# A change to a kernel

A Trainium2 kernel in raw Bass. Each change is traced through the code before it is run; then its result is given, and at the end why.

## The inputs

From the reference program:

~~~python
kernel_name = 'mk_rec_standalone_d1_rec_r8_2739f8'
_drawn_inputs = setup_inputs
def setup_inputs(seed: int=0):
    np.random.seed(seed)
    _w = jnp.asarray
    def _rec_inputs():
        import jax
        import jax.numpy as jnp
        _rk = jax.random.key(seed)
        r_diag_idx = jax.random.randint(jax.random.fold_in(_rk, 1), (2048, 32, 8), 0, 12500, jnp.int32)
        r_proc_idx = jax.random.randint(jax.random.fold_in(_rk, 2), (2048, 32, 8), 0, 12500, jnp.int32)
        return (r_diag_idx, r_proc_idx)
    r_diag_idx, r_proc_idx = _rec_inputs()
    def _L0_rec_setup():
        import jax, jax.numpy as jnp
        import numpy as np
        def _pool(embedding, idx):
            e = embedding[idx]
            return e.mean(axis=2).sum(axis=1)
        def _lstm(x, W_ih, W_hh, b_ih, b_hh):
            H = W_hh.shape[1]
            gx = x @ W_ih.T + (b_ih + b_hh)
            def step(carry, gx_t):
                h, c = carry
                gates = gx_t + h @ W_hh.T
                i, f, g, o = jnp.split(gates, 4)
                i, f, o = (jax.nn.sigmoid(i), jax.nn.sigmoid(f), jax.nn.sigmoid(o))
                g = jnp.tanh(g)
                c = f * c + i * g
                h = o * jnp.tanh(c)
                return ((h, c), h)
            h0 = jnp.zeros((H,), x.dtype)
            c0 = jnp.zeros((H,), x.dtype)
            _, hs = jax.lax.scan(step, (h0, c0), gx)
            return hs
        key = jax.random.key(seed)
        ks = jax.random.split(key, 12)
        T, A, B = (1024, 32, 8)
        V, D = (12500, 128)
        H1, H2, C = (512, 256, 100)
        s = 0.05
        return {'diag_idx': jax.random.randint(ks[0], (T, A, B), 0, V), 'proc_idx': jax.random.randint(ks[1], (T, A, B), 0, V), 'embedding': jax.random.normal(ks[2], (V, D), jnp.float32) * s, 'W_ih': jax.random.normal(ks[3], (4 * H1, 2 * D), jnp.float32) * s, 'W_hh': jax.random.normal(ks[4], (4 * H1, H1), jnp.float32) * s, 'b_ih': jax.random.normal(ks[5], (4 * H1,), jnp.float32) * s, 'b_hh': jax.random.normal(ks[6], (4 * H1,), jnp.float32) * s, 'W1': jax.random.normal(ks[7], (H2, H1), jnp.float32) * s, 'b1': jax.random.normal(ks[8], (H2,), jnp.float32) * s, 'W_out': jax.random.normal(ks[9], (C, H2), jnp.float32) * s, 'b_out': jax.random.normal(ks[10], (C,), jnp.float32) * s}
    _L0_rec_all = _L0_rec_setup()
    _L0_rec_in = {k: v for k, v in _L0_rec_all.items() if k in ('embedding', 'W_ih', 'W_hh', 'b_ih', 'b_hh', 'W1', 'b1', 'W_out', 'b_out')}
    del _L0_rec_all
    return {'r_diag_idx': r_diag_idx, 'r_proc_idx': r_proc_idx, 'L0_rec_embedding': _L0_rec_in['embedding'], 'L0_rec_W_ih': _L0_rec_in['W_ih'], 'L0_rec_W_hh': _L0_rec_in['W_hh'], 'L0_rec_b_ih': _L0_rec_in['b_ih'], 'L0_rec_b_hh': _L0_rec_in['b_hh'], 'L0_rec_W1': _L0_rec_in['W1'], 'L0_rec_b1': _L0_rec_in['b1'], 'L0_rec_W_out': _L0_rec_in['W_out'], 'L0_rec_b_out': _L0_rec_in['b_out']}
def setup_inputs(seed=0):
    import zlib
    import numpy as np
    out = dict(_drawn_inputs(seed))
    spreads = {}
    factors = {}
    for name, (base, spread) in spreads.items():
        noise = np.random.default_rng([zlib.crc32(name.encode()), seed]).standard_normal(out[name].shape)
        drawn = base * np.exp(spread * noise) if base else spread * noise
        out[name] = jnp.asarray(drawn.astype(out[name].dtype))
    for name, factor in factors.items():
        out[name] = (out[name] * factor).astype(out[name].dtype)
    return out
~~~

## The kernel

This version passes the check below. Parts that the changes do not touch are left out, as marked.

~~~python
from contextlib import ExitStack
import concourse.bass as bass
from concourse import mybir
ALU = mybir.AluOpType
ACT = mybir.ActivationFunctionType
AX = mybir.AxisListType
F32 = mybir.dt.float32
BF16 = mybir.dt.bfloat16
I32 = mybir.dt.int32
I16 = mybir.dt.int16
P = 128
T = 2048
V, D = 12500, 128
POOLED = 256
MEAN_OVER = 8
HALVES = POOLED // P
ROWS = 2 * T
LO = 128
# ... lines 19 to 28 stand in the diff
STAGED = 4
H = 512
G4 = 4 * H
KH = H // P
NJ = H // P
CH = 32
L = T // CH
WARM = 52
# ... lines 37 to 42 stand in the diff
    with ctx:
        def sb(name, shape, dt):
            return ctx.enter_context(nc.sbuf_tensor(name, shape, dt))
        def sem(name):
            return ctx.enter_context(nc.semaphore(name))
# ... lines 48 to 55 stand in the diff
        ramp = sb("ramp", [P, LO], I16)
        ramp32 = counts[:, 0:2 * LO].bitcast(I32)
        ident = sb("ident", [P, P], F32)
        shift = sb("shift", [P, P], F32)
# ... lines 60 to 65 stand in the diff
        def tpart(n, k):
            return tparts_v[:, k * THI:(k + 1) * THI, n, :]
        def cnt(buf):
            return counts[:, buf * HI * BLOCK:(buf + 1) * HI * BLOCK].rearrange("p (h r) -> p h r", r=BLOCK)
        UC = UNIT * HALVES
        def lo_codes(buf):
            at = buf * UC * CODE
            return codes[:, at:at + UC * LO].rearrange("p (c v) -> p c v", v=LO)
        def hi_codes(buf):
            at = buf * UC * CODE + UC * LO
            return codes[:, at:at + UC * HI].rearrange("p (c v) -> p c v", v=HI)
        SW = THI * D
        late_stage = counts[:, HI * BLOCK:HI * BLOCK + 2 * (TCHUNKS - STAGED) * SW].bitcast(F32)
        def stage(k):
            if k < STAGED:
                return whh[:, k * SW:(k + 1) * SW]
# ... lines 82 to 91 stand in the diff
        taken = [0]
# ... lines 93 to 106 stand in the diff
        agree_row = carve(1)
        redo = carve(1).bitcast(I32)
        w1_sb = carve(KH * H2).rearrange("p (k n) -> p k n", k=KH)
        wo_sb = carve(2 * C).rearrange("p (k n) -> p k n", k=2)
        b1_sb = carve(2)
        bo_sb = carve(C)
        h1 = [carve(2 * 512).rearrange("p (m n) -> p m n", m=2) for _ in range(2)]
        out_sb = carve(T // P * C).rearrange("p (n c) -> p n c", c=C)
# ... lines 115 to 133 stand in the diff
        rest1_done, rest2_done = sem("rest1_done"), sem("rest2_done")
        ones_set, ident_set, shift_set, biassel_set = (sem(x) for x in ("ones_set", "ident_set", "shift_set",
                                                                         "biassel_set"))
        ramp_ready = sem("ramp_ready")
        blank = sem("blank")
        whh_in, wih_in, bias_in, head_in = sem("whh_in"), sem("wih_in"), sem("bias_in"), sem("head_in")
# ... lines 140 to 146 stand in the diff
        compare = sem("compare")
        compare_step = sem("compare_step")
# ... lines 149 to 151 left out
        h1_full = sem("h1_full")
        h1_ready = sem("h1_ready")
# ... lines 154 to 163 stand in the diff
                self.o = sem(name + "_o")
                self.terms = sem(name + "_terms")
                self.c = sem(name + "_c")
                self.h = sem(name + "_h")
# ... lines 168 to 176 stand in the diff
        block = ctx.enter_context(nc.Block())
        @block.sync
        def _(sp):
            def load_raw(b, buf):
                sp.dma_start(raw[:, buf, :], raw_idx[b]).then_inc(raw_in[buf], 16)
            load_raw(0, 0)
            load_raw(1, 1)
            full = table[0:(HI - 1) * LO, :].rearrange("(h l) d -> l h d", l=LO)
            for k in range(TCHUNKS):
                if k < TCHUNKS - 1:
                    sp.dma_start(stage(k).rearrange("p (h d) -> p h d", d=D),
                                 full[:, k * THI:(k + 1) * THI, :]).then_inc(table_in[k], 16)
                else:
                    sp.dma_start(stage(k)[:, 0:(THI - 1) * D].rearrange("p (h d) -> p h d", d=D),
                                 full[:, k * THI:HI - 1, :]).then_inc(table_in[k], 16)
# ... lines 192 to 209 stand in the diff
            sp.dma_start(b1_sb, b1).then_inc(head_in, 16)
            sp.dma_start(bo_sb[0:1, :], b_out).then_inc(head_in, 16)
            out_v = out.rearrange("(n p) c -> p n c", p=P)
            for n in range(4):
                sp.wait_ge(y_out, 4 * n + 4)
                sp.dma_start(out_v[:, 4 * n:4 * n + 4, :], out_sb[:, 4 * n:4 * n + 4, :]).then_inc(stored, 16)
            sp.wait_ge(stored, 16 * 4)
# ... lines 217 to 238 stand in the diff
                        pe.wait_ge(low_done, hi // THI + 1)
                    mm = nc.tensor.matmul(ps[:, X_BANK + par, 0:3 * D], c[:, hi, :], parts(hi),
                                          start=(hi == 0), stop=(hi == HI - 1))
                if u == of - 1:
                    mm.then_inc(x_full, 1)
            def turn(b, par):
# ... lines 245 to 343 stand in the diff
            def hidden(n):
                for m in range(2):
# ... lines 346 to 348 left out
                    for k in range(KH):
                        mm = nc.tensor.matmul(ps[:, q % 4, :], w1_sb[:, k, m * P:(m + 1) * P],
                                              hs_flat[:, k, 512 * n:512 * n + 512],
                                              start=(k == 0), stop=(k == KH - 1))
                    mm.then_inc(h1_full, 1)
            def head(n):
                pe.wait_ge(h1_ready, 2 * n + 2)
                for t in range(4):
# ... lines 357 to 361 left out
                    for m in range(2):
                        mm = nc.tensor.matmul(o, h1[n % 2][:, m, P * t:P * t + P], wo_sb[:, m, :],
                                              start=False, stop=(m == 1))
                    mm.then_inc(y_full, 1)
# ... lines 366 to 371 left out
        def _(act):
            def split(step):
                if step < TCHUNKS:
                    act.wait_ge(table_in[step], 32 if step == TCHUNKS - 1 else 16)
                    nc.scalar.activation(tpart(0, step), stage_v(step), ACT.Copy).then_inc(top_done, 1)
                if 0 <= step - 1 < TCHUNKS:
                    act.wait_ge(rest1_done, step)
                    nc.scalar.activation(tpart(1, step - 1), stage_v(step - 1), ACT.Copy).then_inc(mid_done, 1)
# ... lines 380 to 431 stand in the diff
                with redo_needed(act, 1):
                    with act.Fori(1, CH - 1) as n:
                        run(again, n * L)
                act.nop()
            act.wait_ge(head_in, 64)
            for n in range(4):
                if n >= 2:
                    act.wait_ge(y_full, 4 * (n - 1))
                for m in range(2):
                    q = 2 * n + m
                    act.wait_ge(h1_full, q + 1)
                    nc.scalar.activation(h1[n % 2][:, m, :], ps[:, q % 4, :], ACT.Relu,
                                         bias=b1_sb[:, m:m + 1]).then_inc(h1_ready, 1)
        @block.vector
        def _(dve):
            nc.vector.memset(biassel[:, :], 0.0).then_inc(biassel_zero, 1)
            dve.wait_ge(biassel_zero, 1)
            for q in range(3):
                last = nc.vector.memset(biassel[32 * q:32 * q + 2, :], 1.0)
            last.then_inc(biassel_set, 1)
# ... lines 452 to 454 left out
            def decode(b, buf):
                dve.wait_ge(raw_in[buf], 16 * b + 16)
                low16 = raw[:, buf, :].bitcast(I16).rearrange("p (c e) -> p c e", e=2)[:, :, 0:1]\
                    .to_broadcast([P, BLOCK * HALVES, 2])
                nc.vector.tensor_scalar(lo2[:, :, :], low16, LO - 1, None, ALU.bitwise_and).then_inc(decoded, 1)
                nc.vector.tensor_scalar(hi2[:, :, :], low16, 7, None, ALU.logical_shift_right).then_inc(decoded, 1)
            def one_hot(codes_v, n, pairs, u):
# ... lines 462 to 522 stand in the diff
                nc.vector.tensor_copy(start, ps[:, S_BANK, 0:2 * P]).then_inc(done, 1)
            def vote(n):
                dve.wait_ge(seam2, n + 1)
                nc.vector.tensor_tensor(diff, ps[:, S_BANK, 0:2 * P], start, ALU.subtract).then_inc(compare_step, 1)
                dve.wait_ge(compare_step, 3 * n + 1)
                nc.vector.tensor_tensor(sq, diff, diff, ALU.mult).then_inc(compare_step, 1)
                dve.wait_ge(compare_step, 3 * n + 2)
                nc.vector.tensor_scalar(agree, sq, TOL * TOL, None, ALU.is_le).then_inc(compare_step, 1)
# ... lines 531 to 541 stand in the diff
            with redo_needed(dve, 0):
                dve.wait_ge(main.kept, L + 2)
# ... lines 544 to 546 left out
                with redo_needed(dve, 1):
                    with dve.Fori(1, CH - 1) as n:
                        dve.wait_ge(again.kept, n * L + 2)
# ... lines 550 to 553 left out
            for y in range(T // P):
                dve.wait_ge(y_full, y + 1)
                nc.vector.tensor_copy(out_sb[:, y, :], ps[:, 4 + y % 2, 0:C]).then_inc(y_out, 1)
        @block.gpsimd
        def _(pool):
            nc.gpsimd.iota(ramp32, pattern=[[1, LO]], base=0, channel_multiplier=0).then_inc(ramp_ready, 1)
            nc.gpsimd.memset(stage(TCHUNKS - 1)[:, (THI - 1) * D:THI * D], 0.0).then_inc(tail_zero, 1)
# ... lines 561 to 564 left out
            nc.gpsimd.affine_select(out=ident[:, :], in_=ident[:, :], compare_op=ALU.not_equal, fill=1.0,
                                    base=0, pattern=[[-1, P]], channel_multiplier=1).then_inc(ident_set, 1)
            nc.gpsimd.affine_select(out=shift[:, :], in_=shift[:, :], compare_op=ALU.not_equal, fill=1.0,
                                    base=1, pattern=[[-1, P]], channel_multiplier=1).then_inc(blank, 1)
            pool.wait_ge(blank, 3)
            nc.gpsimd.memset(shift[:, :].rearrange("p (j c) -> p j c", c=CH)[:, :, 0:1], 0.0).then_inc(shift_set, 1)
            def rest(n, k, wait, done):
                pool.wait_ge(wait, k + 1)
                nc.gpsimd.tensor_tensor(stage_v(k), stage_v(k), tpart(n, k), ALU.subtract).then_inc(done, 1)
# ... lines 574 to 578 left out
            def sum_parts(b, par):
                pool.wait_ge(x_out, b + 1)
                top, mid, low = (xparts[:, par, n * D:(n + 1) * D] for n in range(3))
                nc.gpsimd.tensor_tensor(mid, mid, low, ALU.add).then_inc(x_half, 1)
                pool.wait_ge(x_half, b + 1)
                nc.gpsimd.tensor_tensor(top, top, mid, ALU.add).then_inc(x_summed, 1)
# ... lines 585 to 594 stand in the diff
                                          hT[1 - par].rearrange("p (k c) -> p k c", k=KH).unsqueeze(3))\
                        .then_inc(r.kept, 1)
            def keep_last(r, l, par):
                if r.keep:
                    h = hT[1 - par].rearrange("p (k c) -> p k c", k=KH).unsqueeze(3)
# ... lines 600 to 618 stand in the diff
                run(again, 0)
                with redo_needed(pool, 1):
                    with pool.Fori(1, CH - 1) as n:
                        run(again, n * L)
                pool.nop()
def kernel(r_diag_idx, r_proc_idx, L0_rec_embedding, L0_rec_W_ih, L0_rec_W_hh, L0_rec_b_ih, L0_rec_b_hh,
           L0_rec_W1, L0_rec_b1, L0_rec_W_out, L0_rec_b_out):
    import numpy as np
    import concourse.bacc as bacc
# ... lines 628 to 634 stand in the diff
    def tall(w):
        n = w.shape[0]
        return w.reshape(n, -1, P).transpose(2, 1, 0).reshape(P, -1)
# ... lines 638 to 657 left out
~~~

## The check

Each version is built for the chip and then run in the instruction-level simulator with its race detector on. The run must end, and the outputs must be finite and agree with the reference within bounds. A version can fail by a data race, a semaphore race, a deadlock, NaN or inf, wrong values, a read of memory that it has not written, or a refusal by the build. The simulator fills memory that was never written with NaN and refuses most reads of bytes that still belong to an earlier tile.

## Change 1, to the kernel above

~~~diff
--- before.py
+++ after.py
@@ -19,10 +19,8 @@
 HI = -(-V // LO)
 BLOCK = 128
 BLOCKS = ROWS // BLOCK
-UNIT = 16
+UNIT = 8
 UNITS = BLOCK // UNIT
-GROUP = 8
-GROUPS = BLOCK // GROUP
 CODE = LO + HI
 TCHUNKS = 7
 THI = HI // TCHUNKS
@@ -37,6 +35,9 @@
 TOL = 2.0 ** -19
 H2 = 256
 C = 100
+FIRST = L - WARM
+WARM_BLOCKS = WARM // 2
+HALF = UNITS // 2
 GIF, OUTG = (0, 0, 384), (1, 384, 128)
 def lstm_kernel(nc, raw_idx, table, w_ih, w_hh, b_ih, b_hh, w1, b1, w_out, b_out, out):
     ctx = ExitStack()
@@ -48,8 +49,9 @@
         tparts = sb("tparts", [P, 3 * HI * D], BF16)
         counts = sb("counts", [P, 2 * HI * BLOCK], BF16)
         codes = sb("codes", [P, 2 * UNIT * HALVES * CODE], BF16)
-        xT = sb("xT", [P, ROWS], F32)
         whh = sb("whh", [P, KH * G4], F32)
+        wih_sb = sb("wih", [P, 2 * G4], F32)
+        bias3 = sb("bias3", [P, G4], BF16)
         raw = sb("raw", [P, 2, BLOCK * HALVES], I32)
         lo2 = sb("lo2", [P, BLOCK * HALVES, 2], I16)
         hi2 = sb("hi2", [P, BLOCK * HALVES, 2], I16)
@@ -60,6 +62,8 @@
         biassel = sb("biassel", [P, CH], BF16)
         ones = sb("ones", [P, P], F32)
         xparts = sb("xparts", [P, 2, 3 * D], F32)
+        xT_new = sb("xT_new", [P, 2, BLOCK], F32)
+        xT_old = sb("xT_old", [P, 2, BLOCK], F32)
         tparts_v = tparts[:, :].rearrange("p (h n d) -> p h n d", n=3, d=D)
         def parts(hi):
             return tparts[:, hi * 3 * D:(hi + 1) * 3 * D]
@@ -82,10 +86,8 @@
             return late_stage[:, (k - STAGED) * SW:(k - STAGED + 1) * SW]
         def stage_v(k):
             return stage(k).rearrange("p (h d) -> p h d", d=D)
-        late = codes[:, :].bitcast(F32)
-        wih = late[:, 0:2 * G4].rearrange("p (k n) -> p k n", k=2)
-        bias = late[:, 2 * G4:3 * G4]
-        bias3 = codes[:, 6 * G4:7 * G4]
+        bias = whh[:, 0:G4]
+        wih = wih_sb[:, :].rearrange("p (k n) -> p k n", k=2)
         hs = counts[:, 0:2 * KH * T].bitcast(F32).rearrange("p (k c l) -> p k c l", k=KH, c=CH)
         hs_flat = counts[:, 0:2 * KH * T].bitcast(F32).rearrange("p (k t) -> p k t", k=KH)
         rest = tparts[:, :].bitcast(F32)
@@ -93,14 +95,15 @@
         def carve(n):
             taken[0] += n
             return rest[:, taken[0] - n:taken[0]]
-        gc = carve(2 * P)
-        sig_if = carve(2 * P)
-        products = carve(2 * P)
+        def tile(name, n):
+            return sb(name, [P, n], F32)[:, :]
+        gc = tile("gc", 2 * P)
+        sig_if = tile("sig_if", 2 * P)
+        products = tile("products", 2 * P)
         tanh_g, c_now = gc[:, 0:P], gc[:, P:2 * P]
-        sig_o, tanh_c, h_now = (carve(P) for _ in range(3))
-        hT = [carve(P) for _ in range(2)]
-        xs = [carve(2 * CH).rearrange("p (s c) -> p s c", s=2) for _ in range(2)]
-        start = carve(2 * P)
+        sig_o, tanh_c, h_now = (tile(name, P) for name in ("sig_o", "tanh_c", "h_now"))
+        hT = [tile(f"hT{i}", P) for i in range(2)]
+        start = tile("start", 2 * P)
         diff = carve(2 * P)
         sq = carve(2 * P)
         agree = carve(2 * P)
@@ -115,19 +118,28 @@
         whh_v = whh[:, :].rearrange("p (k n) -> p k n", k=KH)
         ps = ctx.enter_context(nc.psum_tensor("ps", [P, 8, 512], F32))
         X_BANK = 4
-        XT_BANK = 6
-        T_BANK, S_BANK = 6, 7
+        T_BANK = 6
+        S_BANK = 7
+        def xT_ps(par):
+            return ps[:, T_BANK, par * BLOCK:(par + 1) * BLOCK]
+        hT_ps = ps[:, T_BANK, 2 * P:3 * P]
+        def early(par):
+            return lambda rows, s: ps[rows, S_BANK, 0:3 * P] if s == 0 else ps[rows, X_BANK + par, 3 * P:4 * P]
+        def later(par):
+            return lambda rows, s: ps[rows, 2 * par + s, 0:(3 * P if s == 0 else P)]
+        EVERY = slice(0, P)
         raw_in = [sem(f"raw_in{i}") for i in range(2)]
         decoded = sem("decoded")
         codes_ready = sem("codes_ready")
-        group_full = sem("group_full")
-        group_out = sem("group_out")
+        counts_full = sem("counts_full")
+        counts_out = sem("counts_out")
         x_full = sem("x_full")
         x_out = sem("x_out")
         x_half = sem("x_half")
         x_summed = sem("x_summed")
         xT_full = sem("xT_full")
         xT_out = sem("xT_out")
+        xT_kept = [sem(f"xT_kept{i}") for i in range(2)]
         table_in = [sem(f"table_in{k}") for k in range(TCHUNKS)]
         tail_zero = sem("tail_zero")
         top_done, mid_done, low_done = sem("top_done"), sem("mid_done"), sem("low_done")
@@ -140,7 +152,7 @@
         bias_zero = sem("bias_zero")
         biassel_zero = sem("biassel_zero")
         bias_split = sem("bias_split")
-        zero_state = sem("zero_state")
+        warm_c_zero = sem("warm_c_zero")
         seam1 = sem("seam1")
         seam1_set = sem("seam1_set")
         seam2 = sem("seam2")
@@ -154,10 +166,11 @@
         y_full = sem("y_full")
         y_out = sem("y_out")
         stored = sem("stored")
+        x_dram = nc.dram_tensor("x_dram", (BLOCKS, P, BLOCK), F32, kind="Internal").ap()
         class Run:
-            def __init__(self, name, first, steps, keep):
-                self.first, self.steps, self.keep = first, steps, keep
-                self.xs_ready = sem(name + "_xs_ready")
+            def __init__(self, name, keep):
+                self.keep = keep
+                self.x_in = [sem(f"{name}_x_in{i}") for i in range(2)]
                 self.full = [sem(f"{name}_full{s}") for s in range(2)]
                 self.gif = sem(name + "_gif")
                 self.tc = sem(name + "_tc")
@@ -168,9 +181,9 @@
                 self.turned = sem(name + "_turned")
                 self.hT = sem(name + "_hT")
                 self.kept = sem(name + "_kept")
-        warm = Run("warm", L - WARM, WARM, False)
-        main = Run("main", 0, L, True)
-        again = Run("again", 0, L, True)
+        warm = Run("warm", False)
+        main = Run("main", True)
+        again = Run("again", True)
         def redo_needed(eng, n):
             eng.wait_ge(redo_set, n + 1)
             return eng.If(eng.value_load(redo[0:1, 0:1], min_val=0, max_val=1) > 0)
@@ -192,18 +205,48 @@
                     sp.wait_ge(tail_zero, 1)
                     sp.dma_start(stage(k)[0:V - (HI - 1) * LO, (THI - 1) * D:THI * D],
                                  table[(HI - 1) * LO:V, :]).then_inc(table_in[k], 16)
-            with sp.Fori(0, BLOCKS // 2 - 1) as i:
-                for buf in range(2):
-                    sp.wait_ge(decoded, i * 4 + 2 * buf + 2)
-                    load_raw(2 * i + buf + 2, buf)
-            sp.wait_ge(low_done, TCHUNKS)
-            sp.dma_start(whh[:, :], w_hh).then_inc(whh_in, 16)
-            sp.wait_ge(group_full, BLOCKS * GROUPS)
-            sp.dma_start(late[:, 0:2 * G4], w_ih).then_inc(wih_in, 16)
+            sp.dma_start(wih_sb[:, :], w_ih).then_inc(wih_in, 16)
             sp.wait_ge(bias_zero, 1)
             for q in range(3):
                 sp.dma_start(bias[32 * q:32 * q + 1, :], b_ih).then_inc(bias_in, 16)
                 sp.dma_start(bias[32 * q + 1:32 * q + 2, :], b_hh).then_inc(bias_in, 16)
+            def next_raw(b, buf):
+                sp.wait_ge(decoded, 2 * b + 2)
+                load_raw(b + 2, buf)
+            def keep_x(b, par, slot):
+                sp.wait_ge(xT_out, b + 1)
+                sp.dma_start(x_dram[slot], xT_new[:, par, :]).then_inc(xT_kept[par], 16)
+            for b in range(3):
+                next_raw(b, b % 2)
+                if b == 2:
+                    sp.wait_ge(bias_split, 5)
+                    sp.dma_start(whh[:, :], w_hh).then_inc(whh_in, 16)
+                    keep_x(0, 0, FIRST // 2)
+            with sp.Fori(0, WARM_BLOCKS // 2 - 1) as i:
+                for e in range(2):
+                    next_raw(2 * i + e + 3, 1 - e)
+                    keep_x(2 * i + e + 1, 1 - e, 2 * i + e + 1 + FIRST // 2)
+            for b in range(WARM_BLOCKS + 1, BLOCKS + 2):
+                if b + 2 < BLOCKS:
+                    next_raw(b, b % 2)
+                keep_x(b - 2, b % 2, (b - 2 + FIRST // 2) % (BLOCKS))
+            def run(r, base):
+                for m in range(2):
+                    sp.dma_start(xT_old[:, m, :], x_dram[m]).then_inc(r.x_in[m], 16)
+                with sp.Fori(1, L // 4) as i:
+                    for m in range(2):
+                        sp.wait_ge(r.full[1], base + 4 * i + 2 * m - 2)
+                        sp.dma_start(xT_old[:, m, :], x_dram[2 * i + m]).then_inc(r.x_in[m], 16)
+            for par in range(2):
+                sp.wait_ge(xT_kept[par], 16 * (BLOCKS // 2))
+            run(main, 0)
+            with redo_needed(sp, 0):
+                run(again, 0)
+                with redo_needed(sp, 1):
+                    with sp.Fori(1, CH - 1) as n:
+                        sp.wait_ge(again.full[1], n * L)
+                        run(again, n * L)
+                sp.nop()
             sp.wait_ge(x_full, BLOCKS)
             sp.dma_start(w1_sb, w1.rearrange("p (k n) -> p k n", k=KH)).then_inc(head_in, 16)
             sp.dma_start(wo_sb, w_out.rearrange("p (k n) -> p k n", k=2)).then_inc(head_in, 16)
@@ -217,22 +260,20 @@
         @block.tensor
         def _(pe):
             def histogram(b, u, first_block=False):
-                buf = u % 2
-                lo, hi = lo_codes(buf), hi_codes(buf)
+                lo, hi = lo_codes(u % 2), hi_codes(u % 2)
                 pe.wait_ge(codes_ready, b * UNITS + u + 1)
-                for g in range(UNIT // GROUP):
-                    if not (first_block and u == 0):
-                        pe.wait_ge(group_out, b * GROUPS + 2 * u + g - 1)
-                    for r in range(GROUP):
-                        at = HI * (r % 4)
-                        for half in range(HALVES):
-                            col = (g * GROUP + r) * HALVES + half
-                            mm = nc.tensor.matmul(ps[:, 2 * g + r // 4, at:at + HI], lo[:, col, :], hi[:, col, :],
-                                                  start=(half == 0), stop=(half == HALVES - 1))
-                    mm.then_inc(group_full, 1)
+                if not (first_block and u < 2):
+                    pe.wait_ge(counts_out, b * UNITS + u - 1)
+                for r in range(UNIT):
+                    at = HI * (r % 4)
+                    for half in range(HALVES):
+                        col = r * HALVES + half
+                        mm = nc.tensor.matmul(ps[:, 2 * (u % 2) + r // 4, at:at + HI], lo[:, col, :], hi[:, col, :],
+                                              start=(half == 0), stop=(half == HALVES - 1))
+                mm.then_inc(counts_full, 1)
             def pool_slice(b, par, u, of, table_waits=False):
                 if u == 0:
-                    pe.wait_ge(group_out, b * GROUPS + GROUPS)
+                    pe.wait_ge(counts_out, b * UNITS + UNITS)
                 c = cnt(par)
                 for hi in range(HI * u // of, HI * (u + 1) // of):
                     if table_waits and (hi % THI == 0 or hi == HI * u // of):
@@ -245,99 +286,130 @@
                 pe.wait_ge(x_summed, b + 1)
                 nc.tensor.transpose(ps[:, XT_BANK, par * BLOCK:(par + 1) * BLOCK], xparts[:, par, 0:D],
                                     ident[:, :]).then_inc(xT_full, 1)
-            for u in range(UNITS):
-                histogram(0, u, first_block=True)
-            pe.wait_ge(ident_set, 1)
-            for u in range(UNITS):
-                histogram(1, u)
-                pool_slice(0, 0, u, UNITS, table_waits=True)
-            with pe.Fori(0, BLOCKS // 2 - 1) as i:
-                for par in range(2):
-                    for u in range(UNITS):
-                        histogram(2 * i + par + 2, u)
-                        pool_slice(2 * i + par + 1, 1 - par, u, UNITS)
-                        if u == 2:
-                            turn(2 * i + par, par)
-            pool_slice(BLOCKS - 1, 1, 0, 2)
-            turn(BLOCKS - 2, 0)
-            pool_slice(BLOCKS - 1, 1, 1, 2)
-            turn(BLOCKS - 1, 1)
             def quad(j):
                 return slice(CH * j, CH * j + CH)
-            def bias_part(par, seg):
+            def bias_part(place, seg):
                 s, c0, n = seg
                 for j in range(NJ):
-                    nc.tensor.matmul(ps[quad(j), 2 * par + s, 0:n], biassel[:, :],
+                    nc.tensor.matmul(place(quad(j), s), biassel[:, :],
                                      bias3[:, j * 512 + c0:j * 512 + c0 + n], start=True, stop=False)
-            def x_part(par, seg):
+            def x_part(place, seg, x, ks=(0, 1)):
                 s, c0, n = seg
-                for k in range(2):
+                for k in ks:
                     for j in range(NJ):
-                        nc.tensor.matmul(ps[quad(j), 2 * par + s, 0:n], xs[par][:, k, :],
+                        nc.tensor.matmul(place(quad(j), s), x[:, CH * k:CH * k + CH],
                                          wih[:, k, j * 512 + c0:j * 512 + c0 + n], start=False, stop=False)
-            def h_part(r, par, seg):
+            def h_part(r, place, seg, par):
                 s, c0, n = seg
                 for k in range(KH):
                     for j in range(NJ):
-                        mm = nc.tensor.matmul(ps[quad(j), 2 * par + s, 0:n], hT[par][:, CH * k:CH * k + CH],
+                        mm = nc.tensor.matmul(place(quad(j), s), hT[par][:, CH * k:CH * k + CH],
                                               whh_v[:, k, j * 512 + c0:j * 512 + c0 + n],
                                               start=False, stop=(k == KH - 1))
                 mm.then_inc(r.full[s], 1)
-            def step(r, s, par, more):
-                h_part(r, par, GIF)
-                h_part(r, par, OUTG)
-                if more:
-                    bias_part(1 - par, OUTG)
-                    bias_part(1 - par, GIF)
-                    pe.wait_ge(r.xs_ready, s + 2)
-                    x_part(1 - par, OUTG)
+            def turn_h(r, s):
                 pe.wait_ge(r.h, s + 1)
-                nc.tensor.transpose(ps[:, T_BANK, 0:P], h_now, ident[:, :]).then_inc(r.turned, 1)
-                if more:
-                    x_part(1 - par, GIF)
+                nc.tensor.transpose(hT_ps, h_now, ident[:, :]).then_inc(r.turned, 1)
+            def turn_x(b, par):
+                pe.wait_ge(x_summed, b + 1)
+                nc.tensor.transpose(xT_ps(par), xparts[:, par, 0:D], ident[:, :]).then_inc(xT_full, 1)
+            def beside(u, b, par):
+                v, place = u % HALF, early(1 - par)
+                half = u // HALF
+                s = 2 * b + half
+                x = xT_new[:, par, half * 2 * CH:(half + 1) * 2 * CH]
+                if v == 0:
+                    bias_part(place, OUTG)
+                    bias_part(place, GIF)
+                    pe.wait_ge(xT_out, b + 1)
+                    x_part(place, OUTG, x)
+                    x_part(place, GIF, x)
+                if v == 2:
+                    pe.wait_ge(warm.hT, s + 1)
+                    h_part(warm, place, GIF, half)
+                if v == 3:
+                    h_part(warm, place, OUTG, half)
+                if v == 6:
+                    turn_h(warm, s)
+            def body(b, par, table_waits=False, pool=True, turn=True, steps=True):
+                for u in range(UNITS):
+                    histogram(b, u, first_block=not pool)
+                    if pool:
+                        pool_slice(b - 1, 1 - par, u, UNITS, table_waits)
+                    if turn and u == 3:
+                        turn_x(b - 2, par)
+                    if steps:
+                        beside(u, b - 3, 1 - par)
+            body(0, 0, pool=False, turn=False, steps=False)
+            pe.wait_ge(ident_set, 1)
+            body(1, 1, table_waits=True, turn=False, steps=False)
+            body(2, 0, steps=False)
+            pe.wait_ge(wih_in, 16)
+            pe.wait_ge(whh_in, 16)
+            pe.wait_ge(bias_split, 5)
+            pe.wait_ge(biassel_set, 1)
+            with pe.Fori(0, WARM_BLOCKS // 2) as i:
+                for e in range(2):
+                    body(2 * i + e + 3, 1 - e)
+            for b in range(WARM_BLOCKS + 3, BLOCKS):
+                body(b, b % 2, steps=False)
+            pool_slice(BLOCKS - 1, 1, 0, 2)
+            turn_x(BLOCKS - 2, 0)
+            pool_slice(BLOCKS - 1, 1, 1, 2)
+            turn_x(BLOCKS - 1, 1)
+            def step(r, s, q, more):
+                par = q % 2
+                h_part(r, later(par), GIF, par)
+                h_part(r, later(par), OUTG, par)
+                if more is not None:
+                    place = later(1 - par)
+                    n = (q + 1) % 4
+                    x = xT_old[:, n // 2, n % 2 * 2 * CH:(n % 2 + 1) * 2 * CH]
+                    bias_part(place, OUTG)
+                    bias_part(place, GIF)
+                    if n % 2 == 0:
+                        pe.wait_ge(r.x_in[n // 2], more)
+                    x_part(place, OUTG, x)
+                    x_part(place, GIF, x, (0,))
+                turn_h(r, s)
+                if more is not None:
+                    x_part(place, GIF, x, (1,))
                     pe.wait_ge(r.hT, s + 1)
-            def run(r, base, begin):
-                bias_part(0, OUTG)
-                bias_part(0, GIF)
-                pe.wait_ge(r.xs_ready, base + 1)
-                x_part(0, OUTG)
-                x_part(0, GIF)
+            def run(r, base, turns, begin):
+                bias_part(later(0), OUTG)
+                bias_part(later(0), GIF)
+                pe.wait_ge(r.x_in[0], turns + 16)
+                x_part(later(0), OUTG, xT_old[:, 0, 0:2 * CH])
+                x_part(later(0), GIF, xT_old[:, 0, 0:2 * CH])
                 begin()
-                with pe.Fori(0, r.steps // 2 - 1) as i:
-                    for par in range(2):
-                        step(r, base + 2 * i + par, par, True)
-                for par in range(2):
-                    step(r, base + r.steps - 2 + par, par, par == 0)
+                with pe.Fori(0, L // 4 - 1) as i:
+                    for q in range(4):
+                        step(r, base + 4 * i + q, q, turns + 16 * i + (32 if q == 3 else 16))
+                for q in range(4):
+                    step(r, base + L - 4 + q, q, turns + 4 * L if q < 3 else None)
             def seam(done):
                 nc.tensor.matmul(ps[:, S_BANK, 0:P], shift[:, :], c_now, start=True, stop=True)
                 nc.tensor.matmul(ps[:, S_BANK, P:2 * P], h_now, shift[:, :], start=True, stop=True).then_inc(done, 1)
-            def begin_warm():
-                pe.wait_ge(zero_state, 2)
-                pe.wait_ge(whh_in, 16)
-            pe.wait_ge(wih_in, 16)
-            pe.wait_ge(bias_split, 5)
-            pe.wait_ge(biassel_set, 1)
             pe.wait_ge(shift_set, 1)
-            run(warm, 0, begin_warm)
             seam(seam1)
-            run(main, 0, lambda: pe.wait_ge(seam1_set, 1))
+            run(main, 0, 0, lambda: pe.wait_ge(seam1_set, 1))
             def vote(n):
                 seam(seam2)
                 pe.wait_ge(compare, n + 1)
-                nc.tensor.matmul(ps[0:1, T_BANK, 0:1], agree_row, ones[:, 0:1], start=True, stop=True)\
+                nc.tensor.matmul(ps[0:1, S_BANK, 2 * P:2 * P + 1], agree_row, ones[:, 0:1], start=True, stop=True)\
                     .then_inc(agree_sum, 1)
             vote(0)
             pe.wait_ge(main.kept, L + 2)
             with redo_needed(pe, 0):
                 pe.wait_ge(restarted, 1)
-                run(again, 0, lambda: None)
+                run(again, 0, 0, lambda: None)
                 vote(1)
                 pe.wait_ge(again.kept, L + 2)
                 with redo_needed(pe, 1):
                     with pe.Fori(1, CH - 1) as n:
                         seam(seam2)
                         pe.wait_ge(restarted, n + 1)
-                        run(again, n * L, lambda: None)
+                        run(again, n * L, n * 4 * L, lambda: None)
                     pe.wait_ge(again.kept, (CH - 1) * L + 2)
                 pe.nop()
             pe.wait_ge(head_in, 64)
@@ -380,52 +452,72 @@
                 if 0 <= step - 2 < TCHUNKS:
                     act.wait_ge(rest2_done, step - 1)
                     nc.scalar.activation(tpart(2, step - 2), stage_v(step - 2), ACT.Copy).then_inc(low_done, 1)
-            def counts_out(b, par, g):
-                act.wait_ge(group_full, b * GROUPS + g + 1)
+            def take_counts(b, par, g):
+                act.wait_ge(counts_full, b * UNITS + g + 1)
                 at = ps[:, 2 * (g % 2):2 * (g % 2) + 2, 0:4 * HI].rearrange("p b (r h) -> p h b r", h=HI)
-                nc.scalar.activation(cnt(par)[:, :, g * GROUP:(g + 1) * GROUP].rearrange("p h (b r) -> p h b r", b=2),
-                                     at, ACT.Copy).then_inc(group_out, 1)
+                nc.scalar.activation(cnt(par)[:, :, g * UNIT:(g + 1) * UNIT].rearrange("p h (b r) -> p h b r", b=2),
+                                     at, ACT.Copy).then_inc(counts_out, 1)
             def x_rows_out(b, par):
                 act.wait_ge(x_full, b + 1)
                 nc.scalar.activation(xparts[:, par, :], ps[:, X_BANK + par, 0:3 * D], ACT.Copy,
                                      scale=1.0 / MEAN_OVER).then_inc(x_out, 1)
             def x_turned_out(b, par):
                 act.wait_ge(xT_full, b + 1)
-                nc.scalar.activation(xT[:, bass.ds(b * BLOCK, BLOCK)], ps[:, XT_BANK, par * BLOCK:(par + 1) * BLOCK],
-                                     ACT.Copy).then_inc(xT_out, 1)
+                nc.scalar.activation(xT_new[:, par, :], xT_ps(par), ACT.Copy).then_inc(xT_out, 1)
+            def act_gif(r, s, place):
+                act.wait_ge(r.full[0], s + 1)
+                nc.scalar.activation(sig_if, place(EVERY, 0)[:, P:3 * P], ACT.Sigmoid)
+                nc.scalar.activation(tanh_g, place(EVERY, 0)[:, 0:P], ACT.Tanh).then_inc(r.gif, 1)
+            def act_o(r, s, place):
+                act.wait_ge(r.full[1], s + 1)
+                nc.scalar.activation(sig_o, place(EVERY, 1), ACT.Sigmoid).then_inc(r.o, 1)
+            def act_c(r, s):
+                act.wait_ge(r.c, s + 1)
+                nc.scalar.activation(tanh_c, c_now, ACT.Tanh).then_inc(r.tc, 1)
+            def body(b, par, turn=True, steps=True, stored=None, parts=False):
+                if turn:
+                    x_rows_out(b - 2, par)
+                for u in range(UNITS):
+                    if parts and u % 2 == 0:
+                        split(u // 2)
+                    take_counts(b, par, u)
+                    if turn and u == 5:
+                        if stored is not None:
+                            act.wait_ge(xT_kept[par], stored)
+                        x_turned_out(b - 2, par)
+                    if steps:
+                        s = 2 * (b - 3) + u // HALF
+                        if u % HALF == 2:
+                            act_gif(warm, s, early(par))
+                        if u % HALF == 3:
+                            act_o(warm, s, early(par))
+                        if u % HALF == 4:
+                            act_c(warm, s)
             act.wait_ge(ones_set, 1)
             nc.scalar.activation(xparts[:, 0, 0:1], ones[:, 0:1], ACT.Sigmoid)
-            for g in range(GROUPS):
-                if g % 2 == 0:
-                    split(g // 2)
-                counts_out(0, 0, g)
-            split(UNITS)
+            body(0, 0, turn=False, steps=False, parts=True)
+            split(UNITS // 2)
             act.wait_ge(low_done, TCHUNKS)
-            for g in range(GROUPS):
-                counts_out(1, 1, g)
-            with act.Fori(0, BLOCKS // 2 - 1) as i:
-                for par in range(2):
-                    x_rows_out(2 * i + par, par)
-                    for g in range(GROUPS):
-                        counts_out(2 * i + par + 2, par, g)
-                        if g == 8:
-                            x_turned_out(2 * i + par, par)
+            body(1, 1, turn=False, steps=False)
+            body(2, 0, steps=False)
+            body(3, 1)
+            with act.Fori(0, WARM_BLOCKS // 2 - 1) as i:
+                for e in range(2):
+                    body(2 * i + e + 4, e, stored=16 * i + 16)
+            body(WARM_BLOCKS + 2, 0, stored=8 * WARM_BLOCKS)
+            for b in range(WARM_BLOCKS + 3, BLOCKS):
+                body(b, b % 2, steps=False, stored=16 * ((b - 2) // 2))
             for par in range(2):
                 x_rows_out(BLOCKS - 2 + par, par)
+                act.wait_ge(xT_kept[par], 16 * (BLOCKS // 2 - 1))
                 x_turned_out(BLOCKS - 2 + par, par)
-            def step(r, s, par):
-                act.wait_ge(r.full[0], s + 1)
-                nc.scalar.activation(sig_if, ps[:, 2 * par, P:3 * P], ACT.Sigmoid)
-                nc.scalar.activation(tanh_g, ps[:, 2 * par, 0:P], ACT.Tanh).then_inc(r.gif, 1)
-                act.wait_ge(r.full[1], s + 1)
-                nc.scalar.activation(sig_o, ps[:, 2 * par + 1, 0:P], ACT.Sigmoid).then_inc(r.o, 1)
-                act.wait_ge(r.c, s + 1)
-                nc.scalar.activation(tanh_c, c_now, ACT.Tanh).then_inc(r.tc, 1)
             def run(r, base):
-                with act.Fori(0, r.steps // 2) as i:
+                with act.Fori(0, L // 2) as i:
                     for par in range(2):
-                        step(r, base + 2 * i + par, par)
-            run(warm, 0)
+                        s = base + 2 * i + par
+                        act_gif(r, s, later(par))
+                        act_o(r, s, later(par))
+                        act_c(r, s)
             run(main, 0)
             with redo_needed(act, 0):
                 run(again, 0)
@@ -462,61 +554,77 @@
                 c = pairs[:, UC * u:UC * u + UC, :].unsqueeze(2).to_broadcast([P, UC, n // 2, 2])
                 r = ramp[:, 0:n].rearrange("p (v e) -> p v e", e=2).unsqueeze(1).to_broadcast([P, UC, n // 2, 2])
                 return nc.vector.tensor_tensor(codes_v.rearrange("p c (v e) -> p c v e", e=2), c, r, ALU.is_equal)
-            def code_block(pair, b, buf, first=False):
-                if not first:
-                    dve.wait_ge(codes_ready, b * UNITS)
-                decode(pair, buf)
-                dve.wait_ge(decoded, 2 * b + 2)
-                for u in range(UNITS):
-                    if not (first and u < 2):
-                        dve.wait_ge(group_full, b * GROUPS + 2 * (u - 1))
-                    one_hot(lo_codes(u % 2), LO, lo2, u)
-                    one_hot(hi_codes(u % 2), HI, hi2, u).then_inc(codes_ready, 1)
-            code_block(0, 0, 0, first=True)
-            code_block(0, 1, 1)
-            with dve.Fori(1, BLOCKS // 2) as i:
-                for buf in range(2):
-                    code_block(i, 2 * i + buf, buf)
-            dve.wait_ge(group_full, BLOCKS * GROUPS)
-            nc.vector.memset(bias3, 0.0)
-            nc.vector.memset(bias, 0.0).then_inc(bias_zero, 1)
-            dve.wait_ge(bias_in, 16 * 6)
-            dve.wait_ge(bias_zero, 1)
-            done = 0
-            for part_n in range(3):
-                for q in range(part_n, 3):
-                    rows = slice(32 * q, 32 * q + 32)
-                    last = nc.vector.tensor_copy(bias3[rows, :], bias[rows, :])
-                last.then_inc(bias_split, 1)
-                done += 1
-                if part_n < 2:
-                    dve.wait_ge(bias_split, done)
-                    for q in range(part_n + 1, 3):
-                        rows = slice(32 * q, 32 * q + 32)
-                        last = nc.vector.tensor_tensor(bias[rows, :], bias[rows, :], bias3[rows, :], ALU.subtract)
-                    last.then_inc(bias_split, 1)
-                    done += 1
-                    dve.wait_ge(bias_split, done)
-            dve.wait_ge(x_full, BLOCKS)
-            nc.vector.memset(hT[0], 0.0).then_inc(zero_state, 1)
-            nc.vector.memset(c_now, 0.0).then_inc(zero_state, 1)
-            dve.wait_ge(zero_state, 2)
-            def step(r, s, par):
+            def dve_c(r, s):
                 dve.wait_ge(r.gif, s + 1)
                 nc.vector.tensor_tensor(products, sig_if, gc, ALU.mult).then_inc(r.terms, 1)
                 dve.wait_ge(r.terms, s + 1)
                 nc.vector.tensor_tensor(c_now, products[:, 0:P], products[:, P:2 * P], ALU.add).then_inc(r.c, 1)
+            def dve_h(r, s):
                 dve.wait_ge(r.o, s + 1)
                 dve.wait_ge(r.tc, s + 1)
                 nc.vector.tensor_tensor(h_now, sig_o, tanh_c, ALU.mult).then_inc(r.h, 1)
+            def dve_hT(r, s, par):
                 if r.keep:
                     dve.wait_ge(r.kept, s + 1)
                 dve.wait_ge(r.turned, s + 1)
-                nc.vector.tensor_copy(hT[1 - par], ps[:, T_BANK, 0:P]).then_inc(r.hT, 1)
+                nc.vector.tensor_copy(hT[1 - par], hT_ps).then_inc(r.hT, 1)
+            def body(b, buf, turn, steps=True, first=False):
+                if not first:
+                    dve.wait_ge(codes_ready, b * UNITS)
+                decode(turn, buf)
+                dve.wait_ge(decoded, 2 * b + 2)
+                for u in range(UNITS):
+                    if not (first and u < 2):
+                        dve.wait_ge(counts_full, b * UNITS + u - 1)
+                    one_hot(lo_codes(u % 2), LO, lo2, u)
+                    one_hot(hi_codes(u % 2), HI, hi2, u).then_inc(codes_ready, 1)
+                    if steps:
+                        s = 2 * (b - 3) + u // HALF
+                        if u % HALF == 4:
+                            dve_c(warm, s)
+                        if u % HALF == 5:
+                            dve_h(warm, s)
+                        if u % HALF == 7:
+                            dve_hT(warm, s, u // HALF)
+            def split_biases():
+                dve.wait_ge(bias_in, 16 * 6)
+                done = 0
+                for part_n in range(3):
+                    for q in range(part_n, 3):
+                        rows = slice(32 * q, 32 * q + 32)
+                        last = nc.vector.tensor_copy(bias3[rows, :], bias[rows, :])
+                    last.then_inc(bias_split, 1)
+                    done += 1
+                    if part_n < 2:
+                        dve.wait_ge(bias_split, done)
+                        for q in range(part_n + 1, 3):
+                            rows = slice(32 * q, 32 * q + 32)
+                            last = nc.vector.tensor_tensor(bias[rows, :], bias[rows, :], bias3[rows, :], ALU.subtract)
+                        last.then_inc(bias_split, 1)
+                        done += 1
+                        dve.wait_ge(bias_split, done)
+            nc.vector.memset(hT[0], 0.0).then_inc(warm.hT, 1)
+            nc.vector.memset(c_now, 0.0).then_inc(warm_c_zero, 1)
+            nc.vector.memset(bias3[96:128, :], 0.0)
+            body(0, 0, 0, steps=False, first=True)
+            body(1, 1, 0, steps=False)
+            dve.wait_ge(low_done, TCHUNKS)
+            nc.vector.memset(bias, 0.0).then_inc(bias_zero, 1)
+            body(2, 0, 1, steps=False)
+            split_biases()
+            dve.wait_ge(warm_c_zero, 1)
+            with dve.Fori(0, WARM_BLOCKS // 2) as i:
+                for e in range(2):
+                    body(2 * i + e + 3, 1 - e, i + 1 + e)
+            for b in range(WARM_BLOCKS + 3, BLOCKS):
+                body(b, b % 2, b // 2, steps=False)
             def run(r, base):
-                with dve.Fori(0, r.steps // 2) as i:
+                with dve.Fori(0, L // 2) as i:
                     for par in range(2):
-                        step(r, base + 2 * i + par, par)
+                        s = base + 2 * i + par
+                        dve_c(r, s)
+                        dve_h(r, s)
+                        dve_hT(r, s, par)
             def from_seam(done):
                 nc.vector.tensor_copy(c_now, ps[:, S_BANK, 0:P])
                 nc.vector.tensor_copy(hT[0], ps[:, S_BANK, P:2 * P])
@@ -531,11 +639,10 @@
                 dve.wait_ge(compare_step, 3 * n + 3)
                 nc.vector.tensor_reduce(agree_row, agree, AX.X, ALU.add).then_inc(compare, 1)
                 dve.wait_ge(agree_sum, n + 1)
-                nc.vector.tensor_scalar(redo[0:1, :], ps[0:1, T_BANK, 0:1], float(2 * P * P), None, ALU.is_lt)\
+                nc.vector.tensor_scalar(redo[0:1, :], ps[0:1, S_BANK, 2 * P:2 * P + 1], float(2 * P * P), None, ALU.is_lt)\
                     .then_inc(redo_set, 1)
-            run(warm, 0)
             dve.wait_ge(seam1, 1)
-            dve.wait_ge(warm.hT, WARM)
+            dve.wait_ge(warm.hT, WARM + 1)
             from_seam(seam1_set)
             run(main, 0)
             vote(0)
@@ -585,10 +692,6 @@
             with pool.Fori(0, BLOCKS // 2) as i:
                 for par in range(2):
                     sum_parts(2 * i + par, par)
-            x_v = xT[:, :].rearrange("p (s c l) -> p s c l", s=2, c=CH)
-            def fetch(r, l, par):
-                nc.gpsimd.tensor_copy(xs[par].unsqueeze(3), x_v[:, :, :, bass.ds(l + r.first, 1)])\
-                    .then_inc(r.xs_ready, 1)
             def keep(r, l, par):
                 if r.keep:
                     nc.gpsimd.tensor_copy(hs[:, :, :, bass.ds(l, 1)],
@@ -600,19 +703,14 @@
                     one = ones[:, :].rearrange("p (k c) -> p k c", k=KH).unsqueeze(3)
                     nc.gpsimd.tensor_tensor(hs[:, :, :, l:l + 1], h, one, ALU.mult).then_inc(r.kept, 1)
             def run(r, base):
-                for par in range(2):
-                    fetch(r, par, par)
-                with pool.Fori(0, r.steps // 2 - 1) as i:
+                with pool.Fori(0, L // 2 - 1) as i:
                     for par in range(2):
                         pool.wait_ge(r.hT, base + 2 * i + par + 1)
-                        fetch(r, 2 * i + par + 2, par)
                         keep(r, 2 * i + par, par)
                 for par in range(2):
-                    pool.wait_ge(r.hT, base + r.steps - 1 + par)
-                    keep_last(r, r.steps - 2 + par, par)
-            pool.wait_ge(xT_out, BLOCKS)
+                    pool.wait_ge(r.hT, base + L - 1 + par)
+                    keep_last(r, L - 2 + par, par)
             pool.sem_inc(main.kept, 2)
-            run(warm, 0)
             run(main, 0)
             with redo_needed(pool, 0):
                 pool.sem_inc(again.kept, 2)
@@ -628,7 +726,8 @@
     from concourse.bass_utils import run_bass_kernel_spmd
     def a(x):
         return np.asarray(x)
-    idx = np.stack([a(r_diag_idx), a(r_proc_idx)]).reshape(BLOCKS, BLOCK, HALVES, P).transpose(0, 3, 1, 2)
+    idx = np.stack([a(r_diag_idx), a(r_proc_idx)]).reshape(2, CH, BLOCKS, 2, HALVES, P)
+    idx = np.roll(idx.transpose(2, 5, 3, 0, 1, 4), -(FIRST // 2), axis=0)
     order = [2, 0, 1, 3]
     def gates(w):
         return w.reshape(4, NJ, P, -1)[order].transpose(1, 0, 2, 3).reshape(G4, -1)
~~~

### Trace

1. The diff, hunk by hunk.
- Constants: `UNIT` 16→8, so UNITS=16; `GROUP` goes. With L=64 and WARM=52: FIRST=12, WARM_BLOCKS=26, HALF=8. HI=98, THI=14, BLOCKS=32.
- Buffers: `xT` goes; `wih`, `bias3`, `xT_new`, `xT_old` and the state tiles get their own SBUF; `bias` moves onto `whh`.
- PSUM: `early` uses bank 7 and columns 384:512 of banks 4/5; `later` uses banks 0-3; bank 6 holds both `xT_ps` and `hT_ps`.
- Semaphores: `counts_full/out`, `xT_kept`, `x_in`, `warm_c_zero`; DRAM `x_dram`.
- sync: x blocks spill to and reload from `x_dram`. tensor, scalar, vector: warm-up steps interleave with histogram units. gpsimd: `fetch` removed. Host: index reorder and roll.

2. Does SBUF fit? Bytes per partition: tparts 75264, counts 50176, codes 14464, whh 32768, wih 16384, bias3 4096, raw 2048, lo2+hi2 2048, ramp/ident/shift/biassel/ones 1856, xparts 3072, xT_new+xT_old 2048, state 6656. The sum is 210880, against 224−16, about 208 KiB. The earlier layout sums to 212544 the same way. It fits by about 1,900.

3. Do stale names remain? The old `turn` body still names `XT_BANK`, which is gone, but nothing calls it: the new calls are `turn_x`, and `turn` inside `body` is a flag. No NameError arises.

4. Does the x layout agree? The host axes become (BLOCKS, P, t, s, c, half), so the row is 64t+32s+c. `xT_new[:, par, half*2*CH:(half+1)*2*CH]` with `x[:, CH*k:CH*k+CH]` picks t=half, s=k. The roll puts original block (b+6)%32 at b; `keep_x` stores to slots 6..31, then 0..5. Warm step 0 is l=12, slot 6. These match. Any flattening of `idx` stands in lines left out.

5. Startup chain. ACT runs `split(0..7)` inside body 0 and then `split(8)`, so `low_done` reaches 7. DVE waits for 7 before `memset(bias)`, which overlays stage 0/1 in `whh`. sync waits `bias_zero`, loads six biases and raw blocks 2 and 3. `split_biases` waits 96, and `bias_split` reaches 5 before `dma_start(whh[:, :], w_hh)`. The removed `bias_zero` wait is covered through sync and `bias_in`. `bias3` rows 96:128 are zeroed, and the rest is written by copies. It closes.

6. Raw loads. DVE bodies 3 and 4 use turns 1 and 2, equal to b//2; i=12 gives b=27, 28 with turns 13, 14. sync loads b+2 after `decoded >= 2*b+2`: the loop covers b=3..26 and the tail 27..29, loading 29..31. No block is missed.

7. Histogram reuse. PSUM pair u%2 is protected by `counts_out >= 16b+u-1`, and the code buffer by `counts_full >= 16b+u-1`; both cover unit u−2. Columns end at 392, within a bank. `cnt(par)` is overwritten only after `x_rows_out(b-2)` waits `x_full >= b-1`. It closes.

8. Could an interleaved step deadlock? PE h parts at units 2 and 3 need `warm.hT >= s+1`; the initial memset gives 1. ACT follows at units 2-4, DVE `c` at 4 and `h` at 5, PE `turn_h` at 6, DVE `hT` at 7. Each engine's one-hot or count for those units precedes the wait, for example codes 6 after `h`. The step repeats at u=8 of the block. The final wait is `WARM + 1`=53, as 52 steps plus the seed give. No cycle is visible.

9. `xT_new` reuse. ACT body 4 writes block 2 after `xT_kept[0] >= 16`; body 28 writes block 26 after 208, which is blocks 0..24 even. sync has issued those stores, since `keep_x(b-4)` needs only earlier bodies. PE reads of block b−4 finish before ACT passes `warm.full` in body b−1. It closes.

10. Main reload. `xT_old[m]` is replaced after `full[1] >= 4i+2m-2`: at i=1, m=0 this is 2, and steps 0 and 1 have used it. PE waits: q=1, i=0 gives `x_in[1] >= 16`; q=3, i=0 gives `x_in[0] >= 32`; the last is 256=16·16. `again` advances by 4L per round. All counts agree, and two loads never overlap on one semaphore because PE must pass the first.

11. PSUM accumulation. `body(b, par)` calls `beside(u, b-3, 1-par)`, so the place is `early(par)`: OUTG lies in bank 4+par, while `pool_slice(b-1, 1-par, ...)` accumulates in bank 4+(1−par). So `start=True` clears no open sum. GIF sits alone in bank 7, and its previous reader finished before `warm.h`. The sum in bank 4+par is complete at that point. Values are sound.

12. Bank sharing: is PE ordered after `x_rows_out(b-2, par)`, which reads bank 4+par columns 0:384, before `bias_part(place, OUTG)` writes columns 384:512 at u=0? PE has only waited `counts_out` 16b, and ACT starts that read just afterwards. No semaphore orders the two. The columns are disjoint, so no bytes are contested. The Trainium skill's PSUM page warns that simultaneous access to one bank and quadrant collides even at disjoint columns. In time, ACT needs about 0.5 µs, while PE first runs seam-unit work: about six 384-column matmuls, near 1 µs, after that same wait. The two are not shown to overlap, but the margin is only timing.

13. Bank 6: `x_turned_out` follows ACT unit 5, while `turn_h` at PE unit 6 needs only ACT unit 4's tanh plus DVE. This is again unordered, on disjoint columns. DVE's one-hot pair for unit 6 costs about 2 µs before PE may begin its histogram and slice, and ACT needs about 1.2 µs after unit 5's counts. Overlap looks unlikely in time. `turn_x` at u=3 follows the previous `hT` copy through the wait at v=2.

14. Correction to step 12: "seam-unit work" means the u=0 pool slice; the order of waits stands.

15. Tail. PE passes `x_summed` 32 before the seam; `carve` tiles over `tparts` are written only after `seam1`, hence after the last pool slice. `hs` over `counts` follows main's first `hT`. `agree_sum` in bank 7 follows `compare`. The head loads moved later still give 64. sync's read of `redo` precedes the loads that any second vote needs.

16. Forecast: counts, values, space and liveness all close. The riskiest access is `bias_part(place, OUTG)` beside ACT's read of the same bank; its bytes are disjoint and the `counts_out` wait in `pool_slice` plus six matmuls separates them in time. If bank sharing is judged by ordering alone, a race would be met first. A pass is the likelier end.

Verdict before the run: it passes the check (chance of passing: 62 in 100).

### Result

The version failed with a data race.

~~~text
PsumBankConflict: PSUM bank conflict (core 0): PE WRITE(ps) and the earlier Activation READ(ps) both use PSUM bank 5, partitions 0-31, and nothing orders them: the earlier instruction is Activation instruction #73 and engine PE is only synchronized with Activation instructions through #72.
Prior Instruction I-5609 : ACT Activation wait:S[x_full]>=2 out=[dt.float32@xparts_set+384:[[768, 128], [1, 384]]] in=[dt.float32@ps_set+2560:[[4096, 128], [1, 384]], 0, 0.125, 0] func=ActivationFunctionType.Copy  update:S[x_out]++1
Current Instruction I-1436 :  PE Matmult out=[dt.float32@ps_set+2944:[[4096, 32], [1, 128]]] in=[dt.bfloat16@bias3_set+384:[[2048, 128], [1, 128]], dt.bfloat16@biassel_set:[[32, 128], [1, 32]]] start_tensor_calc=True stop_tensor_calc=False tile_size=(128, 32) tile_position=(0, 0) 
~~~

## Trying a fix

Step 12 found it: PE's `bias_part(place, OUTG)` writes bank 5, unordered after ACT's `x_rows_out(1, 1)`, instruction #73 waiting `x_full` 2; PE knows only #72. PE needs `x_out` first. Step 13's bank 6 pair, `turn_h` beside `x_turned_out`, likewise needs `xT_out`.

~~~diff
--- before.py
+++ after.py
@@ -320,4 +320,5 @@
                 x = xT_new[:, par, half * 2 * CH:(half + 1) * 2 * CH]
                 if v == 0:
+                    pe.wait_ge(x_out, b + 2)
                     bias_part(place, OUTG)
                     bias_part(place, GIF)
@@ -331,4 +332,5 @@
                     h_part(warm, place, OUTG, half)
                 if v == 6:
+                    pe.wait_ge(xT_out, b + 2)
                     turn_h(warm, s)
             def body(b, par, table_waits=False, pool=True, turn=True, steps=True):
~~~

In body 3 `beside` has b=0, so `x_out` 2 is exactly ACT's read of block 1, and `xT_out` 2 its turned copy, issued after unit 5. The last pass asks for 27, which body 28 supplies. ACT needs only PE units already issued, so no cycle appears. DVE's read of `hT_ps` becomes ordered through `turned`. The remaining risk is a different race or a limit hidden behind this first stop. Chance of passing: 84 in 100.

The patched version passed the check.

The run confirms that the two waits, `x_out` and `xT_out` at `b + 2`, clear the report and build no deadlock; the patched version was not run on a chip. The patch cures the fault. It gives up only PE's freedom to run beside those two ACT reads, and the interleaving stays. No run tested the bank 6 wait alone, so its need rests on the code.

## Why change 1 failed

The Trainium skill's PSUM page asks for a semaphore guard by bank × quadrant, so disjoint columns do not help. The hazard is real on a chip; whether these two accesses would overlap there is unsettled. Before the change, warm gates used banks 0-3, and `group_out` put each pool slice after ACT's last read of its bank. The warm run's `fetch` came after `pool.wait_ge(xT_out, BLOCKS)`, which kept bank 6 ordered.

The trace in hindsight. Step 12 said "No semaphore orders the two", then let a time estimate set that aside, and step 16 made it the verdict: "separates them in time". The assumption was that the check needs an actual overlap. The PSUM page that step 12 cites already asks for a guard by semaphore.

Step 13 made the same error on bank 6, and the patched version adds a wait there too. That this pair would have been reported next is likely, not run.

Smaller slips: step 5 omits that `next_raw(2, 0)` also loads block 4 before the `w_hh` load, and step 14 mends only a term of step 12, not its reasoning. The sums in steps 2, 6, 9 and 10 recount correctly.

To carry over. When a change lets an engine access a PSUM bank and quadrant that another engine also accesses, even in other columns, find a chain of semaphore waits that puts one access after the other has completed. The increment may come from the earlier access itself or from a later instruction that is ordered after it; a wait on the instruction before it, or an estimate of time, does not order the bank.
